# A change to a kernel

A Trainium2 kernel in raw Bass. Each change is traced through the code before it is run; then its result is given, and at the end why.

## The inputs

From the reference program:

~~~python
kernel_name = 'mk_xattn_seq_d1_seqx_r4_6362f5'
~~~

The reference program's inputs, by name, type and shape:

~~~text
x: float32 [16, 112, 320]
ctx_768: float32 [16, 375, 192]
L0_xattn_n1_g: float32 [320]
L0_xattn_n1_b: float32 [320]
L0_xattn_q1: float32 [320, 320]
L0_xattn_k1: float32 [320, 320]
L0_xattn_v1: float32 [320, 320]
L0_xattn_o1_w: float32 [320, 320]
L0_xattn_o1_b: float32 [320]
L0_xattn_n2_g: float32 [320]
L0_xattn_n2_b: float32 [320]
L0_xattn_q2: float32 [320, 320]
L0_xattn_k2: float32 [192, 320]
L0_xattn_v2: float32 [192, 320]
L0_xattn_o2_w: float32 [320, 320]
L0_xattn_o2_b: float32 [320]
L0_xattn_n3_g: float32 [320]
L0_xattn_n3_b: float32 [320]
L0_xattn_ff_w1: float32 [320, 2560]
L0_xattn_ff_b1: float32 [2560]
L0_xattn_ff_w2: float32 [1280, 320]
L0_xattn_ff_b2: float32 [320]
~~~

## The kernel

This version passes the check below. Parts that the changes do not touch are left out, as marked.

~~~python
from contextlib import ExitStack
import concourse.bass as bass
from concourse import mybir
ALU = mybir.AluOpType
ACT = mybir.ActivationFunctionType
AX = mybir.AxisListType
F32 = mybir.dt.float32
F32R = mybir.dt.float32r
BF16 = mybir.dt.bfloat16
B, N, D = 16, 112, 320
H, DH = 20, 16
CTX, J = 192, 375
# ... lines 13 to 15 left out
T = 2 * N
HG = H // 4
JT, JW = 3, J // 3
KT = 3
FT = F // 128
STACK = 6 * DH
VW = DH + 1
EPS = 1e-05
SCALE = DH ** -0.5
# ... lines 25 to 29 left out
def r32(ap):
    return ap.bitcast(F32R)
class Signal:
    def __init__(self, ctx, nc, name, per, lead=1):
        self.sem = ctx.enter_context(nc.semaphore(name))
        self.per, self.lead = per, lead
    def at(self, p, k):
        if isinstance(p, tuple):
            p, offset = p
            k += offset * self.per
        return p * self.per + (k + self.lead)
# ... lines 41 to 46 left out
class Ring:
    def __init__(self, ctx, nc, name, banks, parts):
        self.ready = Signal(ctx, nc, name + "_ready", 0)
        self.used = [Signal(ctx, nc, f"{name}_used{i}", 0) for i in range(len(banks))]
# ... lines 51 to 56 left out
    def number(self, at, name, every=1):
# ... lines 58 to 61 left out
    def slot(self, at, name):
        start, names, _ = self.parts[at[0]]
        return (start + names.index(name)) % len(self.banks)
    def bank(self, at, name):
        return self.banks[self.slot(at, name)]
    def wait_free(self, eng, at, name):
        u = self.used[self.slot(at, name)]
        eng.wait_ge(u.sem, self.number(at, name, len(self.banks)) + u.lead)
    def wait_used(self, eng, at, name):
        u = self.used[self.slot(at, name)]
        eng.wait_ge(u.sem, self.number(at, name, len(self.banks)) + (1 + u.lead))
    def wait_ready(self, eng, at, name):
        eng.wait_ge(self.ready.sem, self.number(at, name) + (1 + self.ready.lead))
    def release(self, ins, at, name):
        ins.then_inc(self.used[self.slot(at, name)].sem, 1)
def build(nc, x, ctx_t, q1, k1, v1, o1, q2, k2, v2, o2, w1, w2, ln_cols, b1_cols, bias_rows, ident, out):
    top = ExitStack()
    with top:
# ... lines 80 to 86 left out
        def sbt(ctx, name, shape, dt=F32):
            return ctx.enter_context(nc.sbuf_tensor(name, shape, dt))
        ps = top.enter_context(nc.psum_tensor("ps", [128, 8, 512], F32))
        eye = sbt(top, "eye", [128, 128])
        lnc = sbt(top, "lnc", [128, 3, KT, 2])
# ... lines 92 to 127 left out
        def split_lo(eng, W, chunks, which):
            for i in which:
# ... lines 130 to 133 left out
                if kind == "d":
                    eng.tensor_tensor(r32(w[:, 1:4:2, c]), raw[:, 0:2, 0:n], w[:, 0:3:2, c], ALU.subtract)
                    ins = eng.tensor_tensor(r32(w[64:128, 4, c]), raw[64:128, 2, 0:n], w[64:128, 4, c], ALU.subtract)
                elif kind == "c":
                    eng.tensor_tensor(r32(w[:, 1, c]), raw[:, 0, 0:n], w[:, 0, c], ALU.subtract)
                    ins = eng.tensor_tensor(r32(w[64:128, 2, c]), raw[64:128, 1, 0:n], w[64:128, 2, c], ALU.subtract)
                else:
                    flat = raw[:].rearrange("p a b -> p (a b)")[:, 0:n * D].rearrange("p (k m) -> p k m", m=D)
                    ins = eng.tensor_tensor(r32(w[:, c, 1]), flat, w[:, c, 0], ALU.subtract)
# ... lines 143 to 152 left out
        def ln_scale(dve, L, n, p, s, src, batches):
            dve.wait_ge(n.rstd_done.sem, n.rstd_done.at(p, s + 1))
            for b in batches:
                ins = dve.tensor_scalar(L.z[:, b, 0:D], src[:, b, :], n.mv[:, b, 0:1], n.rstd[:, b:b + 1],
                                        ALU.subtract, ALU.mult)
            ins.then_inc(n.z_done.sem, 1)
        def ln_rstd(pool, n, p, s, batches):
            c = slice(batches[0], batches[-1] + 1)
            pool.wait_ge(n.aggr_done.sem, n.aggr_done.at(p, s + 1))
# ... lines 162 to 207 stand in the diff
            st = L.stored[u % len(L.stored)]
            act.wait_ge(st.sem, st.at(p, stored))
            act.copy(L.parts[u % len(L.stored)][0:rows, 0, 0:cols], ps[0:rows, L.dense.bank(at, use), 0:cols])\
               .then_inc(L.part0.sem, 1)
        def part_second(act, L, p, at, u, use, rows, cols, stored):
            L.dense.wait_used(act, at, use)
# ... lines 214 to 221 left out
        def parts_dve(dve, L, p, at, units):
            for u, use, rows, cols, _ in units:
                dve.wait_ge(L.part0.sem, L.part0.at(p, u + 1))
                dve.wait_ge(L.part2.sem, L.part2.at(p, u + 1 - len(L.stored)))
                slot = u % len(L.stored)
                ins = dve.tensor_tensor(L.rest[slot][0:rows, 0:cols], ps[0:rows, L.dense.bank(at, use), 0:cols],
                                        L.parts[slot][0:rows, 0, 0:cols], ALU.subtract)
                L.dense.release(ins, at, use)
        def parts_pool(pool, L, p, units):
            for u, _, rows, cols, _ in units:
                pool.wait_ge(L.part1.sem, L.part1.at(p, u + 1))
                slot = u % len(L.stored)
                pool.tensor_tensor(L.parts[slot][0:rows, 2, 0:cols], L.rest[slot][0:rows, 0:cols],
                                   L.parts[slot][0:rows, 1, 0:cols], ALU.subtract).then_inc(L.part2.sem, 1)
        def store_parts(sp, L, p, u, rows, tiles, cols, dst):
            slot = u % len(L.stored)
            sp.wait_ge(L.part2.sem, L.part2.at(p, u + 1))
            for c in range(3):
                src = L.parts[slot][0:rows, c, 0:tiles * cols]
                if tiles > 1:
                    src = src.rearrange("p (m t) -> p m t", m=tiles)
# ... lines 243 to 245 left out
                sp.dma_start(d, src).then_inc(L.stored[slot].sem, 16)
        def load_stack(sp, stack, parts, src, sem):
            for g, c in enumerate(parts):
                sp.dma_start(stack[DH * g:DH * g + DH], src[c].rearrange("a (h d) t -> d (a h) t", d=DH)).then_inc(sem, 16)
        def max_dve(dve, L, p, m, heads, b, h0, width):
            dve.wait_ge(L.max_ready.sem, L.max_ready.at(p, m + 1))
            src = ps[0:N, L.max_banks[m % len(L.max_banks)], 0:heads * width]
            if heads > 1:
                src = src.rearrange("p (h j) -> p h j", h=heads)
            dve.tensor_reduce(L.mx[:, b, h0:h0 + heads], src, AX.X, ALU.max).then_inc(L.max_used.sem, 1)
        def negmax_dve(dve, L, p, b, m_done):
            dve.wait_ge(L.max_used.sem, L.max_used.at(p, m_done))
            dve.tensor_scalar(L.nm_hi[:, b, :], L.mx[:, b, :], -1.0, None, ALU.mult).then_inc(L.nm_hi_done.sem, 1)
            dve.wait_ge(L.nm_hi_done.sem, L.nm_hi_done.at(p, b + 1))
# ... lines 260 to 284 stand in the diff
            if hg == 0 and jt == 0:
                pe.wait_ge(L.nmrow_loaded[b].sem, L.nmrow_loaded[b].at(p, 32))
            pe.wait_ge(L.exp_done.sem, L.exp_done.at(p, i + 1 - len(L.st_banks)))
            for hh in range(4):
                k0 = keys_at + jt * keys
                mm = pe.matmul(ps[0:keys, L.st_banks[i % len(L.st_banks)], hh * N:hh * N + N], ks[0:STACK + 2, 4 * hg + hh, k0:k0 + keys],
                               L.qs[0:STACK + 2, 4 * hg + hh, b * N:b * N + N], start=True, stop=True)
            mm.then_inc(L.st_ready.sem, 1)
        def exp_act(act, L, p, g, tiles, keys):
            act.wait_ge(L.pv_done.sem, L.pv_done.at(p, g - 1))
            for jt in range(tiles):
                i = g * tiles + jt
                act.wait_ge(L.st_ready.sem, L.st_ready.at(p, i + 1))
                act.activation(L.probs[0:keys, i % (2 * tiles), :], ps[0:keys, L.st_banks[i % len(L.st_banks)], 0:4 * N], ACT.Exp,
                               scale=SCALE).then_inc(L.exp_done.sem, 1)
        def values_pe(pe, L, p, i, values, tiles, keys):
# ... lines 301 to 304 left out
            for hh in range(4):
                h = 4 * (g % HG) + hh
                mm = pe.matmul(ps[32 * hh:32 * hh + VW, L.pv_banks[g % len(L.pv_banks)], 0:N], values[0:keys, jt, h * VW:(h + 1) * VW],
                               L.probs[0:keys, i % (2 * tiles), hh * N:hh * N + N], start=jt == 0, stop=jt == tiles - 1)
            if jt == tiles - 1:
                mm.then_inc(L.pv_done.sem, 1)
        def values_act(act, L, p, g):
            b, hg = divmod(g, HG)
            act.wait_ge(L.pv_done.sem, L.pv_done.at(p, g + 1))
            act.copy(L.ot[:, b, hg * N:hg * N + N], ps[:, L.pv_banks[g % len(L.pv_banks)], 0:N]).then_inc(L.ot_done.sem, 1)
        def tail_turn(pe, L, p, b, at):
            pe.wait_ge(L.ot_done.sem, L.ot_done.at(p, HG * (b + 1)))
            for use, groups in ((f"t{b}a", range(4)), (f"t{b}b", range(4, HG))):
                L.dense.wait_free(pe, at, use)
                for i, hg in enumerate(groups):
                    mm = pe.transpose(ps[0:N, L.dense.bank(at, use), 128 * i:128 * i + 128], L.ot[:, b, hg * N:hg * N + N], eye[:, :])
                mm.then_inc(L.dense.ready.sem, 1)
        def tail_divide(dve, L, p, b, at):
            for half, (use, h0, heads) in enumerate([(f"t{b}a", 0, 16), (f"t{b}b", 16, 4)]):
                L.dense.wait_ready(dve, at, use)
                src = ps[0:N, L.dense.bank(at, use), 0:heads * 32].rearrange("p (h c) -> p h c", c=32)
                dve.reciprocal(L.rsum[:, h0:h0 + heads], src[:, :, DH]).then_inc(L.rsum_done.sem, 1)
                dve.wait_ge(L.rsum_done.sem, L.rsum_done.at(p, 2 * b + half + 1))
                ins = dve.tensor_tensor(L.on[:, h0 * DH:(h0 + heads) * DH].rearrange("p (h d) -> p h d", d=DH), src[:, :, 0:DH],
                                        L.rsum[:, h0:h0 + heads].unsqueeze(2).broadcast_to([N, heads, DH]), ALU.mult)
                L.dense.release(ins, at, use)
        def tail_return(pe, L, b, at):
            use = f"t{b}c"
            L.dense.wait_free(pe, at, use)
            L.dense.wait_used(pe, at, f"t{b}b")
            for kt in range(KT):
                rows = min(128, D - 128 * kt)
                mm = pe.transpose(ps[0:rows, L.dense.bank(at, use), kt * N:kt * N + N], L.on[:, 128 * kt:128 * kt + rows], eye[0:N, 0:N])
            mm.then_inc(L.dense.ready.sem, 1)
        def tail_hi(act, L, p, b, at):
            L.dense.wait_ready(act, at, f"t{b}c")
            bank = L.dense.bank(at, f"t{b}c")
# ... lines 342 to 345 left out
        def tail_lo(dve, L, p, b, at):
            dve.wait_ge(L.on_hi.sem, L.on_hi.at(p, b + 1))
            bank = L.dense.bank(at, f"t{b}c")
            dve.tensor_tensor(r32(L.onT[:, 1:4:2, :]), ps[:, bank, 0:2 * N].rearrange("p (k t) -> p k t", k=2),
                              L.onT[:, 0:3:2, :], ALU.subtract)
            ins = dve.tensor_tensor(r32(L.onT[0:64, 5, :]), ps[0:64, bank, 2 * N:3 * N], L.onT[0:64, 4, :], ALU.subtract)
# ... lines 352 to 355 left out
        def tail_add(dve, L, p, b, at):
            L.dense.wait_ready(dve, at, f"o{b}")
            dve.wait_ge(L.xb_done.sem, L.xb_done.at(p, 1))
            ins = dve.tensor_tensor(L.xo[:, b], ps[0:N, L.dense.bank(at, f"o{b}"), 0:D], L.xb[:, b], ALU.add)
            L.dense.release(ins, at, f"o{b}")
        def rows_product(pe, L, at, use, xT, c0, tokens, w, w0, passes):
            L.dense.wait_free(pe, at, use)
            for i, (xs, ws, rows) in enumerate(passes):
                mm = pe.matmul(ps[0:tokens, L.dense.bank(at, use), 0:D], r32(xT[0:rows, xs, c0:c0 + tokens]),
                               r32(w[0:rows, ws, w0:w0 + D]), start=i == 0, stop=i == len(passes) - 1)
            mm.then_inc(L.dense.ready.sem, 1)
        def cols_product(pe, L, at, use, xT, w, blocks, passes):
            L.dense.wait_free(pe, at, use)
            width = xT.shape[2]
            for j, (w0, m) in enumerate(blocks):
                for i, (xs, ws, rows) in enumerate(passes):
                    mm = pe.matmul(ps[0:m, L.dense.bank(at, use), j * width:j * width + width], r32(w[0:rows, ws, w0:w0 + m]),
                                   r32(xT[0:rows, xs, :]), start=i == 0, stop=i == len(passes) - 1)
            mm.then_inc(L.dense.ready.sem, 1)
        def common(ctx, tag, dense_parts, parts_per, slots, slot_stores, maxima, banks, tiles, part_cols):
            L = Loop()
            L.signals = []
            def sig(name, per, lead=1):
# ... lines 379 to 385 stand in the diff
                n.stats_done = sig(name + "stats_done", calls)
                n.aggr_done = sig(name + "aggr_done", calls)
# ... lines 388 to 394 stand in the diff
                n.ve = sbt(ctx, tag + name + "ve", [N, 2])
                n.rstd = sbt(ctx, tag + name + "rstd", [N, 2])
                return n
            L.sig, L.norm = sig, norm
            L.st_banks, L.max_banks, L.pv_banks, dense_banks = banks
# ... lines 400 to 446 left out
        def load_x(sp, L, n, before, src):
            if before is not None:
                sp.wait_ge(n.z_done.sem, n.z_done.at(before, 1))
            sp.dma_start(L.x[:], src.rearrange("b n d -> n b d")).then_inc(L.x_loaded.sem, 16)
        def load_xb(sp, L, src):
            sp.dma_start(L.xb[:], src.rearrange("b n d -> n b d")).then_inc(L.xb_loaded.sem, 16)
        def bias_add(pool, L, p, row):
            pool.wait_ge(L.xb_loaded.sem, L.xb_loaded.at(p, 16))
            pool.tensor_tensor(L.xb[:], L.xb[:], brow[:, row:row + 1, :].broadcast_to([N, 2, D]), ALU.add).then_inc(L.xb_done.sem, 1)
# ... lines 456 to 460 left out
        wf1 = sbt(top, "wf1", [128, 5, 2 * F])
# ... lines 462 to 474 stand in the diff
            wkv = sbt(ctx, "wkv", [128, 3, 2 * D])
            wvo = sbt(ctx, "wvo", [128, 5, 2 * D])
            chunks = [("d", [(q1, 0, D), (k1, D, D)], wqk, 0, 2 * D),
                      ("d", [(v1, 0, D), (o1, D, D)], wvo, 0, 2 * D),
# ... lines 479 to 504 left out
            with nc.Block() as block:
                @block.sync
                def _(sp):
                    load_x(sp, L, ln1, None, x[0:2])
                    for dst, src in ((eye, ident), (lnc, ln_cols), (b1c, b1_cols), (brow, bias_rows)):
# ... lines 510 to 512 left out
                        sp.dma_start(d, src).then_inc(const_loaded.sem, 16)
# ... lines 514 to 523 left out
                    def load_stacks(row):
                        load_stack(sp, L.qs, Q_PARTS, [qk_scr[bass.ds(row, 1), c, 0:D] for c in range(3)], stack_loaded.sem)
# ... lines 526 to 542 left out
                    wait_stored(0, 48)
                    load_stacks(0)
# ... lines 545 to 550 stand in the diff
                            sp.wait_ge(ctx_lo.sem, ctx_lo.at(p, 2))
                            load_ctx(ctx_t[bass.ds(2 * p + 2, 1)])
# ... lines 553 to 555 left out
                        store_values(at, 1, 2 * p + 1)
                        if at[0] == "loop":
# ... lines 558 to 568 stand in the diff
                            store_values(at, 0, 2 * p + 2)
                            sp.wait_ge(L.st_ready.sem, L.st_ready.at(p, 2 * HG))
# ... lines 571 to 584 left out
                        sp.wait_ge(s.sem, s.at(PAIRS, 0))
# ... lines 586 to 592 stand in the diff
                        blocks = ([(0, 128), (128, 128)], [(256, 128), (384, 128)], [(512, 128)])[i]
                        cols_product(pe, L, at, f"qk{i}", L.hT, wqk, blocks, PASSES_D)
                    def stage_v(at, b):
                        rows_product(pe, L, at, f"v{b}", L.hT, b * N, N, wvo, 0, PASSES_D)
                    def context(p, at, b, i):
                        if i == 0:
                            pe.wait_ge(ctx_lo.sem, ctx_lo.at(p, b + 1))
                        if i < KT:
                            cols_product(pe, L, at, CONTEXT[b][i], ctxT, wkv, [(128 * i, min(128, D - 128 * i))], PASSES_C)
# ... lines 602 to 614 stand in the diff
                    pe.wait_ge(W.lo.sem, 1)
                    for i in range(3):
                        stage_qk(0, ("pro", 0), i)
# ... lines 618 to 625 left out
                    def body(p, at):
# ... lines 627 to 630 left out
                            context(p, at, 1, i)
# ... lines 632 to 642 stand in the diff
                        pe.wait_ge(ks_ones.sem, 1)
                        for g in range(2 * HG):
                            scores_pe(pe, L, p, g, ks, 1, N, (g // HG) * N)
                            if 2 <= g <= 4 and stage:
                                context((p, 1), at, 0, g + 1)
# ... lines 648 to 671 left out
                def _(act):
                    def context_hi(p, b):
                        act.wait_ge(ctx_loaded.sem, ctx_loaded.at(p, 48 * (b + 1)))
                        act.copy(r32(ctxT[:, 0:3:2, :]), ctxr[:, :, :]).then_inc(ctx_hi.sem, 1)
# ... lines 676 to 682 left out
                    def stage_values(at, b):
                        L.dense.wait_ready(act, at, f"v{b}")
                        ins = act.copy(va[:, b].rearrange("p (h c) -> p h c", c=VW)[:, :, 0:DH],
                                       ps[0:N, L.dense.bank(at, f"v{b}"), 0:D].rearrange("p (h d) -> p h d", d=DH))
                        L.dense.release(ins, at, f"v{b}")
# ... lines 688 to 694 stand in the diff
                    for b in range(2):
                        stage_values(("pro", 0), b)
                    parts_act(act, L, 0, ("pro", 0), units_k2[0])
                    context_values(0, ("pro", 0), 0, range(JT))
                    context_hi(0, 1)
                    parts_act(act, L, 0, ("pro", 0), units_k2[1][:2])
# ... lines 701 to 707 stand in the diff
                            context_hi((p, 1), 0)
# ... lines 709 to 741 left out
                def _(dve):
# ... lines 743 to 745 left out
                    dve.wait_ge(L.x_loaded.sem, L.x_loaded.at(0, 16))
# ... lines 747 to 753 stand in the diff
                    ln_stats(dve, L, ln1, 1, 0, L.x, range(2))
                    parts_dve(dve, L, 0, ("pro", 0), units_k2[0])
                    ln_scale(dve, L, ln1, 1, 0, L.x, range(2))
                    parts_dve(dve, L, 0, ("pro", 0), units_k2[1][:2])
                    dve.memset(ks[STACK:STACK + 2], 1.0).then_inc(ks_ones.sem, 1)
# ... lines 759 to 773 stand in the diff
                        else:
                            split_lo(dve, W, chunks, REST[:2])
                        if far:
                            dve.wait_ge(L.x_loaded.sem, L.x_loaded.at((p, 2), 16))
                            ln_stats(dve, L, ln1, (p, 2), 0, L.x, range(2))
# ... lines 779 to 791 left out
                        tail_lo(dve, L, p, 1, at)
# ... lines 793 to 798 stand in the diff
                            split_lo(dve, W, chunks, [i])
# ... lines 800 to 805 left out
                def _(pool):
# ... lines 807 to 812 left out
                    def context_lo(p, b):
                        pool.wait_ge(ctx_hi.sem, ctx_hi.at(p, b + 1))
                        pool.tensor_tensor(r32(ctxT[:, 1, :]), ctxr[:, 0, :], ctxT[:, 0, :], ALU.subtract)
# ... lines 816 to 822 stand in the diff
                    parts_pool(pool, L, 0, units_k2[0])
                    context_lo(0, 1)
                    parts_pool(pool, L, 0, units_k2[1][:2])
# ... lines 826 to 832 stand in the diff
                            parts_pool(pool, L, (p, 1), units_qk)
# ... lines 834 to 844 left out
        with ExitStack() as ctx:
            BODY = ["f0", "f1", "f2", "f3", "nm0", "f4", "f5", "f6", "nm1", "f7", "h0", "h1", "t0a", "t0b", "q0", "t0c", "q1",
                    "o0", "f8", "t1a", "t1b", "t1c", "o1", "f9", "g0", "g1"]
            STAGE = ["h0", "h1", "q0", "q1"]
# ... lines 849 to 854 left out
            BK_ACC = 2
# ... lines 856 to 859 left out
            UR = 5
# ... lines 861 to 885 left out
            with nc.Block() as block:
                @block.sync
                def _(sp):
# ... lines 889 to 896 left out
                    def load_q(s, row):
                        for st in L.stored:
                            sp.wait_ge(st.sem, st.at(s, 48))
                        load_stack(sp, L.qs, Q_PARTS, [q2_scr[bass.ds(row, 1), c] for c in range(3)], q_loaded.sem)
# ... lines 901 to 909 left out
                    load_q(0, 0)
# ... lines 911 to 918 stand in the diff
                            sp.wait_ge(L.pv_done.sem, L.pv_done.at(p, HG))
# ... lines 920 to 934 left out
                def _(pe):
                    def head_max(p, heads):
                        for m in heads:
                            b, h = divmod(m, H)
                            if m == H:
                                pe.wait_ge(k_loaded[1].sem, k_loaded[1].at(p, 96))
# ... lines 941 to 946 stand in the diff
                            for n, (xs, ws, rows) in enumerate(PASSES_D):
                                mm = pe.matmul(ps[:, L.dense.bank(at, f"f{i}"), j * T:j * T + T],
                                               r32(wf1[0:rows, ws, j * F + 128 * i:j * F + 128 * i + 128]),
                                               r32(h3T[0:rows, xs, :]), start=n == 0, stop=n == len(PASSES_D) - 1)
                        mm.then_inc(L.dense.ready.sem, 1)
                    def feed_down(q, t):
# ... lines 953 to 955 left out
                        for b in range(2):
                            for n, (us, ws) in enumerate([(0, 0), (1, 0), (0, 1)]):
                                mm = pe.matmul(ps[0:N, BK_ACC + b, 0:D], r32(uT[:, t % UR, us, b * N:b * N + N]),
                                               r32(wf2[:, t, ws, :]), start=t == 0 and n == 0, stop=t == FT - 1 and n == 2)
                        mm.then_inc(acc_ready.sem, 1)
# ... lines 961 to 971 left out
                    for i in range(2):
                        stage_q(0, ("pro", 0), i)
                    def body(p, at, fed, stage):
                        q = before(p)
                        pe.wait_ge(q_loaded.sem, q_loaded.at(p, 96))
                        pe.wait_ge(k_loaded[0].sem, k_loaded[0].at(p, 96))
# ... lines 978 to 991 stand in the diff
                        else:
# ... lines 993 to 1036 left out
                def _(act):
                    def gelu(q, at, i):
# ... lines 1039 to 1041 left out
                        act.activation(gl[:, i % 2, :], ps[:, L.dense.bank(at, f"f{i}"), T:2 * T], ACT.Gelu,
                                       bias=b1c[:, FT + i:FT + i + 1]).then_inc(gelu_done.sem, 1)
                    def upper(q, at, i):
                        L.dense.wait_used(act, at, f"f{i}")
                        act.wait_ge(acc_ready.sem, acc_ready.at(q, i + 1 - UR))
                        act.copy(r32(uT[:, i % UR, 0, :]), uf[:, i % 2, :]).then_inc(u_hi.sem, 1)
# ... lines 1048 to 1053 left out
                    def body(p, at, fed, stage):
# ... lines 1055 to 1080 left out
                        ln_hi(act, L, ln3, at, ("g0", "g1"), h3T)
# ... lines 1082 to 1084 left out
                    upper(PAIRS - 1, ("epi", PAIRS), FT - 1)
# ... lines 1086 to 1091 stand in the diff
                        ins = dve.scalar_tensor_tensor(out=uf[:, i % 2, :], in0=ps[:, L.dense.bank(at, f"f{i}"), 0:T],
                                                       scalar=b1c[:, i:i + 1], in1=gl[:, i % 2, :], op0=ALU.add, op1=ALU.mult)
                        L.dense.release(ins, at, f"f{i}")
                    def add_out(q):
                        dve.wait_ge(acc_ready.sem, acc_ready.at(q, FT))
                        dve.wait_ge(x3b_done.sem, x3b_done.at(q, 1))
                        for b in range(2):
                            dve.tensor_tensor(x3b[:, b], ps[0:N, BK_ACC + b, 0:D], x3b[:, b], ALU.add).then_inc(acc_used.sem, 1)
# ... lines 1100 to 1107 left out
                    def body(p, at, fed, stage):
                        q = before(p)
                        for i in range(EARLY + 1):
                            if i == 4:
# ... lines 1112 to 1123 stand in the diff
                            dve.wait_ge(L.x_loaded.sem, L.x_loaded.at((p, 1), 16))
                            ln_stats(dve, L, ln2, (p, 1), 0, L.x, range(2))
                            ln_scale(dve, L, ln2, (p, 1), 0, L.x, range(2))
                            ln_whole(dve, L, ln2, (p, 1), at, ("h0", "h1"))
# ... lines 1128 to 1156 left out
                def _(pool):
                    def residual(q, last):
                        pool.wait_ge(out_stored.sem, out_stored.at(last, 16))
                        pool.tensor_tensor(x3b[:], L.xo[:], brow[:, 2:3, :].broadcast_to([N, 2, D]), ALU.add).then_inc(x3b_done.sem, 1)
                    def lower(q, tiles):
                        for i in tiles:
                            pool.wait_ge(u_hi.sem, u_hi.at(q, i + 1))
                            pool.tensor_tensor(r32(uT[:, i % UR, 1, :]), uf[:, i % 2, :], uT[:, i % UR, 0, :],
                                               ALU.subtract).then_inc(u_lo.sem, 1)
# ... lines 1166 to 1169 left out
                    for b in range(2):
                        pool.memset(kc[b][STACK:STACK + 2], 1.0).then_inc(ones_done.sem, 1)
# ... lines 1172 to 1218 left out
~~~

## The check

Each version is built for the chip and then run in the instruction-level simulator with its race detector on. The run must end, and the outputs must be finite and agree with the reference within bounds. A version can fail by a data race, a semaphore race, a deadlock, NaN or inf, wrong values, a read of memory that it has not written, or a refusal by the build. The simulator fills memory that was never written with NaN and refuses most reads of bytes that still belong to an earlier tile.

## Change 1, to the kernel above

~~~diff
--- before.py
+++ after.py
@@ -162,46 +162,44 @@
             pool.tensor_tensor(n.ve[:, c], n.mv[:, c, 1], epsc[:, c], ALU.add).then_inc(n.var_done.sem, 1)
             pool.wait_ge(n.var_done.sem, n.var_done.at(p, s + 1))
             pool.tensor_tensor(n.rstd[:, c], n.ve[:, c], neghalf[:, c], ALU.pow).then_inc(n.rstd_done.sem, 1)
+        def turned(uses):
+            return list(zip(uses, [(0, 1), (2,)] if len(uses) == 2 else [(0,), (1,), (2,)]))
         def ln_turn(pe, L, n, p, at, uses):
             pe.wait_ge(n.z_done.sem, n.z_done.at(p, n.z_done.per))
-            for use, tiles in zip(uses, [(0, 1), (2,)]):
+            for use, tiles in turned(uses):
                 L.dense.wait_free(pe, at, use)
+                for i, kt in enumerate(tiles):
+                    for b in range(2):
+                        c = i * T + b * N
+                        mm = pe.transpose(ps[:, L.dense.bank(at, use), c:c + N], L.z[:, b, 128 * kt:128 * kt + 128], eye[0:N, 0:N])
+                mm.then_inc(L.dense.ready.sem, 1)
+        def ln_hi(act, L, n, at, uses, hT, which=None):
+            for use, tiles in turned(uses) if which is None else [turned(uses)[i] for i in which]:
+                L.dense.wait_ready(act, at, use)
                 bank = L.dense.bank(at, use)
-                for kt in tiles:
-                    for b in range(2):
-                        c = (kt % 2) * T + b * N
-                        mm = pe.transpose(ps[:, bank, c:c + N], L.z[:, b, 128 * kt:128 * kt + 128], eye[0:N, 0:N])
-                mm.then_inc(L.dense.ready.sem, 1)
-        def ln_hi(act, L, n, at, uses, hT, halves=range(2)):
-            if 0 in halves:
-                L.dense.wait_ready(act, at, uses[0])
-                bank = L.dense.bank(at, uses[0])
-                for kt in range(2):
-                    ins = act.activation(r32(hT[:, 2 * kt, :]), ps[:, bank, kt * T:kt * T + T], ACT.Identity,
-                                         scale=lnc[:, n.norm, kt, 0:1], bias=lnc[:, n.norm, kt, 1:2])
-                ins.then_inc(n.h_hi.sem, 1)
-            if 1 in halves:
-                L.dense.wait_ready(act, at, uses[1])
-                bank = L.dense.bank(at, uses[1])
-                for half in range(2):
-                    ins = act.activation(r32(hT[64 * half:64 * half + 64, 4, :]), ps[0:64, bank, 0:T], ACT.Identity,
-                                         scale=lnc[0:64, n.norm, 2, 0:1], bias=lnc[0:64, n.norm, 2, 1:2])
+                for i, kt in enumerate(tiles):
+                    if kt < 2:
+                        ins = act.activation(r32(hT[:, 2 * kt, :]), ps[:, bank, i * T:i * T + T], ACT.Identity,
+                                             scale=lnc[:, n.norm, kt, 0:1], bias=lnc[:, n.norm, kt, 1:2])
+                    else:
+                        for half in range(2):
+                            ins = act.activation(r32(hT[64 * half:64 * half + 64, 4, :]), ps[0:64, bank, 0:T], ACT.Identity,
+                                                 scale=lnc[0:64, n.norm, 2, 0:1], bias=lnc[0:64, n.norm, 2, 1:2])
                 ins.then_inc(n.h_hi.sem, 1)
         def ln_whole(dve, L, n, p, at, uses):
-            for kt in range(KT):
-                rows = min(128, D - 128 * kt)
-                if kt != 1:
-                    dve.wait_ge(n.h_hi.sem, n.h_hi.at(p, 1 + kt // 2))
-                ins = dve.tensor_scalar(L.h[0:rows, kt, :], ps[0:rows, L.dense.bank(at, uses[kt // 2]), (kt % 2) * T:(kt % 2) * T + T],
-                                        lnc[0:rows, n.norm, kt, 0:1], lnc[0:rows, n.norm, kt, 1:2], ALU.mult, ALU.add)
-                if kt:
-                    L.dense.release(ins, at, uses[kt - 1])
+            for u, (use, tiles) in enumerate(turned(uses)):
+                dve.wait_ge(n.h_hi.sem, n.h_hi.at(p, u + 1))
+                for i, kt in enumerate(tiles):
+                    rows = min(128, D - 128 * kt)
+                    ins = dve.tensor_scalar(L.h[0:rows, kt, :], ps[0:rows, L.dense.bank(at, use), i * T:i * T + T],
+                                            lnc[0:rows, n.norm, kt, 0:1], lnc[0:rows, n.norm, kt, 1:2], ALU.mult, ALU.add)
+                L.dense.release(ins, at, use)
         def ln_lo(pool, L, n, at, uses, hT):
-            for kt in range(KT):
-                rows = min(128, D - 128 * kt)
-                if kt != 1:
-                    L.dense.wait_used(pool, at, uses[kt // 2])
-                ins = pool.tensor_tensor(r32(hT[0:rows, 2 * kt + 1, :]), L.h[0:rows, kt, :], hT[0:rows, 2 * kt, :], ALU.subtract)
+            for use, tiles in turned(uses):
+                L.dense.wait_used(pool, at, use)
+                for kt in tiles:
+                    rows = min(128, D - 128 * kt)
+                    ins = pool.tensor_tensor(r32(hT[0:rows, 2 * kt + 1, :]), L.h[0:rows, kt, :], hT[0:rows, 2 * kt, :], ALU.subtract)
             ins.then_inc(n.h_lo.sem, 1)
         def part_first(act, L, p, at, u, use, rows, cols, stored):
             L.dense.wait_ready(act, at, use)
@@ -260,25 +258,19 @@
             dve.tensor_copy(L.nm[:, b, 0:H], L.nm_hi[:, b, :])
             dve.scalar_tensor_tensor(out=L.nm[:, b, H:2 * H], in0=L.mx[:, b, :], scalar=-1.0, in1=L.nm_hi[:, b, :],
                                      op0=ALU.mult, op1=ALU.subtract).then_inc(L.nm_done.sem, 1)
-        def negmax_turn(pe, L, p, at, use, batches):
-            pe.wait_ge(L.nm_done.sem, L.nm_done.at(p, batches[-1] + 1))
-            L.dense.wait_free(pe, at, use)
-            for i, b in enumerate(batches):
-                mm = pe.transpose(ps[:, L.dense.bank(at, use), i * N:i * N + N], L.nm[:, b, :], eye[0:N, 0:N])
-            mm.then_inc(L.dense.ready.sem, 1)
-        def negmax_rows(dve, L, p, at, use, batches):
-            L.dense.wait_ready(dve, at, use)
-            for b in batches:
-                dve.wait_ge(L.nmrow_loaded[b].sem, L.nmrow_loaded[b].at(p, 0))
-            src = ps[0:2 * H, L.dense.bank(at, use), 0:len(batches) * N].rearrange("p (b t) -> p b t", t=N)
-            ins = dve.tensor_copy(L.nmrow[:, batches[0]:batches[-1] + 1, :], src)
-            L.dense.release(ins, at, use)
-        def negmax_send(sp, L, at, use, batches):
-            L.dense.wait_used(sp, at, use)
-            for b in batches:
-                for i in range(2):
-                    sp.dma_start(L.qs[STACK + i:STACK + i + 1, :, b * N:b * N + N], L.nmrow[i * H:i * H + H, b, :])\
-                      .then_inc(L.nmrow_loaded[b].sem, 16)
+        def negmax_turn(pe, L, p, b, bank, wait_free, ready):
+            pe.wait_ge(L.nm_done.sem, L.nm_done.at(p, b + 1))
+            wait_free(pe)
+            pe.transpose(ps[:, bank, 0:N], L.nm[:, b, :], eye[0:N, 0:N]).then_inc(ready.sem, 1)
+        def negmax_rows(dve, L, p, b, bank, wait_ready, used):
+            wait_ready(dve)
+            dve.wait_ge(L.nmrow_loaded[b].sem, L.nmrow_loaded[b].at(p, 0))
+            dve.tensor_copy(L.nmrow[:, b, :], ps[0:2 * H, bank, 0:N]).then_inc(used.sem, 1)
+        def negmax_send(sp, L, b, wait_used):
+            wait_used(sp)
+            for i in range(2):
+                sp.dma_start(L.qs[STACK + i:STACK + i + 1, :, b * N:b * N + N], L.nmrow[i * H:i * H + H, b, :])\
+                  .then_inc(L.nmrow_loaded[b].sem, 16)
         def scores_pe(pe, L, p, i, ks, tiles, keys, keys_at):
             g, jt = divmod(i, tiles)
             b, hg = divmod(g, HG)
@@ -379,7 +371,7 @@
                 s = Signal(ctx, nc, f"{tag}_{name}", per, lead)
                 L.signals.append(s)
                 return s
-            def norm(number, calls):
+            def norm(number, calls, uses=2):
                 n = Norm()
                 n.norm = number
                 name = f"ln{number}_"
@@ -388,7 +380,7 @@
                 n.var_done = sig(name + "var_done", calls)
                 n.rstd_done = sig(name + "rstd_done", calls)
                 n.z_done = sig(name + "z_done", calls)
-                n.h_hi = sig(name + "h_hi", 2)
+                n.h_hi = sig(name + "h_hi", uses)
                 n.h_lo = sig(name + "h_lo", 1)
                 n.stats = sbt(ctx, tag + name + "stats", [N, 2, 6])
                 n.mv = sbt(ctx, tag + name + "mv", [N, 2, 2])
@@ -462,13 +454,19 @@
         wf2 = sbt(top, "wf2", [128, FT, 2, D])
         with ExitStack() as ctx:
             CONTEXT = [[f"c{b}{kind}{m}" for kind in "kv" for m in range(3)] for b in range(2)]
-            BODY = ["h0", "h1", "c1k2", "c1v0", "c1v1", "c1v2", "qk0", "qk1", "qk2", "c0k0", "nm", "c0k1", "c0k2", "c0v0",
+            BODY = ["h0", "h1", "h2", "c1k2", "c1v0", "c1v1", "c1v2", "qk0", "qk1", "qk2", "c0k0", "c0k1", "c0k2", "c0v0",
                     "c0v1", "c0v2", "t0a", "t0b", "v0", "t0c", "o0", "t1a", "t1b", "v1", "c1k0", "t1c", "c1k1", "o1"]
-            STAGE = ["h0", "h1", "qk0", "qk1", "qk2", "v0", "v1"] + CONTEXT[0] + CONTEXT[1][0:2]
+            STAGE = ["h0", "h1", "h2", "qk0", "qk1", "qk2", "v0", "v1"] + CONTEXT[0] + CONTEXT[1][0:2]
             L = common(ctx, "a", [("pro", STAGE, 0, 1), ("loop", BODY, 0, PAIRS - 2),
                                   ("late", BODY, PAIRS - 2, 1), ("last", [n for n in BODY if n not in STAGE], PAIRS - 1, 1)],
-                       9, 3, 16 * 9, 2 * HG, ((0, 1), (2, 3, 0, 1), (2, 3), (4, 5, 6, 7)), 1, 2 * T)
-            ln1 = L.norm(0, 1)
+                       9, 3, 16 * 9, 2 * HG + 2, ((0, 1), (2, 3, 0, 1), (2, 3), (4, 5, 6, 7)), 1, 2 * T)
+            ln1 = L.norm(0, 1, 3)
+            TURN = HG + 1
+            turn_slot = (TURN + 1, 2 * HG + 1)
+            def max_slot(g):
+                return g + (g > TURN)
+            def turn_bank(b):
+                return L.max_banks[turn_slot[b] % len(L.max_banks)]
             raw_rest = overlay("raw_rest", (0,))
             wqk = sbt(ctx, "wqk", [128, 5, 2 * D])
             raw_rest += overlay("raw_rest", (1,))
@@ -545,6 +543,8 @@
                     store_keys(0, 0, range(3), 0)
                     store_values(("pro", 0), 0, 0)
                     store_keys(0, 1, range(2), 1)
+                    def send(p, b):
+                        negmax_send(sp, L, b, lambda e: e.wait_ge(L.max_used.sem, L.max_used.at(p, turn_slot[b] + 1)))
                     def body(p, at):
                         stage = at[0] != "last"
                         if stage:
@@ -558,11 +558,12 @@
                             load_x(sp, L, ln1, (p, 1), x[bass.ds(2 * p + 4, 2)])
                         if not stage:
                             load_weights(sp, W, chunks, REST[1:2])
+                        send(p, 0)
                         if stage:
                             sp.wait_ge(ctx_lo.sem, ctx_lo.at((p, 1), 1))
                             load_ctx(ctx_t[bass.ds(2 * p + 3, 1)])
                             store_qk((p, 1), p + 1, range(2))
-                        negmax_send(sp, L, at, "nm", range(2))
+                        send(p, 1)
                         if stage:
                             store_qk((p, 1), p + 1, range(2, 3))
                             store_keys((p, 1), 0, range(3), 2 * p + 2)
@@ -586,7 +587,7 @@
                 @block.tensor
                 def _(pe):
                     def stage_norm(s, at):
-                        ln_turn(pe, L, ln1, s, at, ("h0", "h1"))
+                        ln_turn(pe, L, ln1, s, at, ("h0", "h1", "h2"))
                     def stage_qk(s, at, i):
                         if i == 0:
                             pe.wait_ge(ln1.h_lo.sem, ln1.h_lo.at(s, 1))
@@ -602,13 +603,16 @@
                         else:
                             rows_product(pe, L, at, CONTEXT[b][i], ctxT, (i - KT) * JW, JW, wkv, D, PASSES_C)
                     def group_max(p, g):
-                        b, hg = divmod(g, HG)
-                        pe.wait_ge(L.max_used.sem, L.max_used.at(p, g - len(L.max_banks) + 1))
+                        (b, hg), m = divmod(g, HG), max_slot(g)
+                        pe.wait_ge(L.max_used.sem, L.max_used.at(p, m - len(L.max_banks) + 1))
                         for hh in range(4):
                             t = slice(b * N, b * N + N)
-                            mm = pe.matmul(ps[0:N, L.max_banks[g % len(L.max_banks)], hh * N:hh * N + N], L.qs[0:STACK, 4 * hg + hh, t],
+                            mm = pe.matmul(ps[0:N, L.max_banks[m % len(L.max_banks)], hh * N:hh * N + N], L.qs[0:STACK, 4 * hg + hh, t],
                                            ks[0:STACK, 4 * hg + hh, t], start=True, stop=True)
                         mm.then_inc(L.max_ready.sem, 1)
+                    def turn(p, b):
+                        k = turn_slot[b] - len(L.max_banks) + 1
+                        negmax_turn(pe, L, p, b, turn_bank(b), lambda e: e.wait_ge(L.max_used.sem, L.max_used.at(p, k)), L.max_ready)
                     pe.wait_ge(const_loaded.sem, 64)
                     pe.wait_ge(init_done.sem, 1)
                     stage_norm(0, ("pro", 0))
@@ -632,11 +636,13 @@
                         pe.wait_ge(stack_loaded.sem, stack_loaded.at(p, stack_loaded.per))
                         for g in range(2 * HG):
                             group_max(p, g)
+                            if g == TURN:
+                                turn(p, 0)
                             if stage and g in (3, 5, 7):
                                 stage_qk((p, 1), at, (g - 3) // 2)
                         if stage:
                             context((p, 1), at, 0, 0)
-                        negmax_turn(pe, L, p, at, "nm", range(2))
+                        turn(p, 1)
                         if stage:
                             for i in range(1, 3):
                                 context((p, 1), at, 0, i)
@@ -688,7 +694,7 @@
                     act.wait_ge(const_loaded.sem, 64)
                     act.wait_ge(init_done.sem, 1)
                     split_hi(act, act.copy, W, chunks, range(1))
-                    ln_hi(act, L, ln1, ("pro", 0), ("h0", "h1"), L.hT)
+                    ln_hi(act, L, ln1, ("pro", 0), ("h0", "h1", "h2"), L.hT)
                     split_hi(act, act.copy, W, chunks, range(1, 3))
                     context_hi(0, 0)
                     parts_act(act, L, 0, ("pro", 0), units_qk)
@@ -701,7 +707,7 @@
                     def body(p, at):
                         stage = at[0] != "last"
                         if stage:
-                            ln_hi(act, L, ln1, at, ("h0", "h1"), L.hT)
+                            ln_hi(act, L, ln1, at, ("h0", "h1", "h2"), L.hT)
                         parts_act(act, L, p, at, units_k2[1][2:])
                         context_values(p, at, 1, range(JT))
                         if stage:
@@ -747,7 +753,7 @@
                     ln_stats(dve, L, ln1, 0, 0, L.x, range(2))
                     ln_scale(dve, L, ln1, 0, 0, L.x, range(2))
                     split_lo(dve, W, chunks, range(1))
-                    ln_whole(dve, L, ln1, 0, ("pro", 0), ("h0", "h1"))
+                    ln_whole(dve, L, ln1, 0, ("pro", 0), ("h0", "h1", "h2"))
                     split_lo(dve, W, chunks, range(1, 3))
                     parts_dve(dve, L, 0, ("pro", 0), units_qk)
                     dve.wait_ge(L.x_loaded.sem, L.x_loaded.at(1, 16))
@@ -759,15 +765,17 @@
                     def body(p, at):
                         stage, far = at[0] != "last", at[0] == "loop"
                         if stage:
-                            ln_whole(dve, L, ln1, (p, 1), at, ("h0", "h1"))
+                            ln_whole(dve, L, ln1, (p, 1), at, ("h0", "h1", "h2"))
                         parts_dve(dve, L, p, at, units_k2[1][2:])
                         for g in range(2 * HG):
-                            max_dve(dve, L, p, g, 4, g // HG, 4 * (g % HG), N)
+                            max_dve(dve, L, p, max_slot(g), 4, g // HG, 4 * (g % HG), N)
                             if g % HG == HG - 1:
-                                negmax_dve(dve, L, p, g // HG, g + 1)
+                                negmax_dve(dve, L, p, g // HG, max_slot(g) + 1)
+                            if g == TURN:
+                                rows(p, 0)
                             if stage and g in (5, 7):
                                 parts_dve(dve, L, (p, 1), at, [units_qk[(g - 5) // 2]])
-                        negmax_rows(dve, L, p, at, "nm", range(2))
+                        rows(p, 1)
                         if stage:
                             parts_dve(dve, L, (p, 1), at, units_qk[2:])
                             parts_dve(dve, L, (p, 1), at, units_k2[0])
@@ -793,6 +801,9 @@
                         if stage:
                             parts_dve(dve, L, (p, 1), at, units_k2[1][1:2])
                         tail_add(dve, L, p, 1, at)
+                    def rows(p, b):
+                        m = turn_slot[b]
+                        negmax_rows(dve, L, p, b, turn_bank(b), lambda e: e.wait_ge(L.max_ready.sem, L.max_ready.at(p, m + 1)), L.max_used)
                     def split(which):
                         for i in which:
                             split_hi(dve, dve.tensor_copy, W, chunks, [i])
@@ -816,7 +827,7 @@
                         pool.tensor_tensor(r32(ctxT[0:64, 3, :]), ctxr[0:64, 1, :], ctxT[0:64, 2, :], ALU.subtract)\
                             .then_inc(ctx_lo.sem, 1)
                     ln_rstd(pool, ln1, 0, 0, range(2))
-                    ln_lo(pool, L, ln1, ("pro", 0), ("h0", "h1"), L.hT)
+                    ln_lo(pool, L, ln1, ("pro", 0), ("h0", "h1", "h2"), L.hT)
                     context_lo(0, 0)
                     parts_pool(pool, L, 0, units_qk)
                     ln_rstd(pool, ln1, 1, 0, range(2))
@@ -826,7 +837,7 @@
                     def body(p, at):
                         stage = at[0] != "last"
                         if stage:
-                            ln_lo(pool, L, ln1, at, ("h0", "h1"), L.hT)
+                            ln_lo(pool, L, ln1, at, ("h0", "h1", "h2"), L.hT)
                         parts_pool(pool, L, p, units_k2[1][2:])
                         if stage:
                             context_lo((p, 1), 0)
@@ -911,8 +922,8 @@
                     def body(p, at, feed, stage):
                         if stage:
                             load_x(sp, L, ln2, p, x1_scr[bass.ds(2 * p + 2, 2)])
-                        negmax_send(sp, L, at, "nm0", range(1))
-                        negmax_send(sp, L, at, "nm1", range(1, 2))
+                        for b in range(2):
+                            negmax_send(sp, L, b, lambda e: L.dense.wait_used(e, at, f"nm{b}"))
                         if stage:
                             sp.wait_ge(L.st_ready.sem, L.st_ready.at(p, HG * JT))
                             load_keys(0, 2 * p + 2)
@@ -941,6 +952,9 @@
                             pe.wait_ge(L.max_used.sem, L.max_used.at(p, m - len(L.max_banks) + 1))
                             pe.matmul(ps[0:N, L.max_banks[m % len(L.max_banks)], 0:J], L.qs[0:STACK, h, b * N:b * N + N],
                                       kc[b][0:STACK, h, 0:J], start=True, stop=True).then_inc(L.max_ready.sem, 1)
+                    def turn(p, at, b):
+                        use = f"nm{b}"
+                        negmax_turn(pe, L, p, b, L.dense.bank(at, use), lambda e: L.dense.wait_free(e, at, use), L.dense.ready)
                     def feed_up(at, i):
                         L.dense.wait_free(pe, at, f"f{i}")
                         for j in range(2):
@@ -978,14 +992,14 @@
                         for i in range(EARLY + 1):
                             head_max(p, heads_before(i))
                             if i == 4:
-                                negmax_turn(pe, L, p, at, "nm0", range(1))
+                                turn(p, at, 0)
                             if fed:
                                 if i == 0:
                                     pe.wait_ge(ln3.h_lo.sem, ln3.h_lo.at(q, 1))
                                 feed_up(at, i)
                                 if 2 <= i < EARLY:
                                     feed_down(q, i - 2)
-                        negmax_turn(pe, L, p, at, "nm1", range(1, 2))
+                        turn(p, at, 1)
                         if fed:
                             feed_down(q, EARLY - 2)
                             feed(q, at, EARLY + 1)
@@ -1086,6 +1100,10 @@
                 @block.vector
                 def _(dve):
                     begin(dve, L)
+                    def rows(p, at, b):
+                        use = f"nm{b}"
+                        negmax_rows(dve, L, p, b, L.dense.bank(at, use), lambda e: L.dense.wait_ready(e, at, use),
+                                    L.dense.used[L.dense.slot(at, use)])
                     def gate(q, at, i):
                         dve.wait_ge(gelu_done.sem, gelu_done.at(q, i + 1))
                         dve.wait_ge(u_lo.sem, u_lo.at(q, i - 1))
@@ -1112,12 +1130,12 @@
                                 negmax_dve(dve, L, p, 0, H)
                             head_max(p, heads_before(i))
                             if i == 4:
-                                negmax_rows(dve, L, p, at, "nm0", range(1))
+                                rows(p, at, 0)
                             if i == EARLY:
                                 negmax_dve(dve, L, p, 1, 2 * H)
                             if fed:
                                 gate(q, at, i)
-                        negmax_rows(dve, L, p, at, "nm1", range(1, 2))
+                        rows(p, at, 1)
                         if fed:
                             gate(q, at, EARLY + 1)
                         if stage:
~~~

### Trace

1. The hunks in order.
- LN helpers: `turned` maps two uses to tiles (0,1),(2) or three uses to (0),(1),(2). PSUM columns become `i * T`. `h_hi` and dense `used` are counted per use.
- `negmax_turn/rows/send` now take one batch and wait callbacks, and `negmax_turn/rows` also a bank.
- `norm` gains `uses`, which is the per-pair count of `h_hi`.
- First-phase setup: `BODY`/`STAGE` gain "h2" and lose "nm"; maxima per pair go from 10 to 12; `TURN` = 6, `turn_slot` = (7, 11), plus `max_slot` and `turn_bank`.
- SP: `send(p,0)` and `send(p,1)` wait on `max_used`.
- PE: `group_max` numbers by `max_slot`; `turn(p,0)` follows g = 6 and `turn(p,1)` replaces the joint turn.
- ACT, DVE and Pool: three LN uses; DVE calls `rows(p,0)` after g = 6 and `rows(p,1)` after g = 9.
- Second phase: nm0 and nm1 go through wrappers over the dense ring.

2. LN with three uses. PE writes h0, h1 and h2, each at columns 0..223 of its own bank. `ln_hi` takes i = 0 each time and increments `h_hi` once per use, so three times, matching `sig(name + "h_hi", uses)` with `ln1 = L.norm(0, 1, 3)`. `ln_whole` waits for `u + 1` and releases each use. `ln_lo` waits for each release, and its single `h_lo` increment follows kt = 2. With two uses the columns are 0, T and 0, the same as the old `(kt % 2) * T`. The waits and counts agree.

3. Second-phase wrappers. `rows` increments `L.dense.used[slot]` by 1, as `release` did. `turn` increments `dense.ready`. The old `nmrow` slice for one batch held the same bytes as `L.nmrow[:, b, :]`. The lambdas in the SP loop are called inside the same trip, so b is current. The behaviour is unchanged.

4. Slot numbering in the first phase. g = 0..6 gives slots 0..6, turn 0 is slot 7, g = 7..9 gives slots 8..10, and turn 1 is slot 11, for a total of 12. DVE increments `max_used` in that order: maxima 0..6, `rows(p,0)` as the eighth, maxima 8..10, `rows(p,1)` as the twelfth. PE increments `max_ready` in the same order. `negmax_dve` waits for 5 and for `max_slot(9) + 1` = 11. The counts hold.

5. Could the cross waits deadlock? PE `turn(p,0)` needs `nm_done` 1, which DVE gives after g = 4, before g = 5. The DVE parts at g = 5 and g = 7 need qk0 and qk1, which PE issues at g = 3 and g = 5. DVE `rows(p,0)` needs `max_ready` 8, which PE gives before g = 7. PE `turn(p,1)` needs `nm_done` 2, after slot 10. No cycle appears in these lines.

6. Bank reuse within the maxima, with `max_banks` = (2, 3, 0, 1). Slot 7 is bank 1 and waits for 4 used (slot 3, bank 1). Slot 8 is bank 2 and waits for 5. Slot 9 is bank 3 and waits for 6. Slot 10 is bank 0 and waits for 7. Slot 11 is bank 1 and waits for 8, the copy of turn 0. All of these are ordered.

7. Bank reuse by the next user. `st_banks` = (0, 1). Formerly the turned maxima sat in a dense bank, 4 to 7. Now turn 1 sits in bank 1. What guards the first scores?
- Score i = 0 writes bank 0, last read by the maximum of slot 10. PE has already passed `nm_done` 2 in `turn(p,1)`, and DVE gives that only after waiting for `max_used` 11. Ordered.
- Score i = 1 writes bank 1, which DVE `rows(p,1)` reads through `dve.tensor_copy(L.nmrow[:, b, :], ps[0:2 * H, bank, 0:N])`. Its waits: the `nmrow_loaded` wait applies only at `hg == 0 and jt == 0`, so not at g = 1; `exp_done.at(p, i + 1 - 2)` is `at(p, 0)`, which belongs to the pair before.

8. Does the wait at i = 0 cover it? It is `L.nmrow_loaded[0].sem, at(p, 32)`. Formerly one send issued both batches after a single DVE copy of both, so this wait implied the copy had finished. Now `send(p,0)` waits only for `max_used` 8, which is `rows(p,0)`. Those DMAs can land well before `rows(p,1)`. The wait on batch 1's rows comes only at g = 5.

9. Do the context products between `turn(p,1)` and the scores cover it? In `BODY`, qk0, qk1 and qk2 are 7, 8 and 9, c0k0 is 10, c0k1 is 11 and c0k2 is 12. With four dense banks, c0k1 waits for qk0's release and c0k2 for qk1's. DVE releases those at g = 5 and g = 7, before `rows(p,1)`. The first product needing qk2's release, which comes after `rows(p,1)`, is c0v0 (13), issued as `context(..., 0, 3)` at g = 2, after score g = 1. In the "last" body there are no context products at all. `ks_ones` is a one-time increment. The diff hunk ends exactly where the printed `pe.wait_ge(ks_ones.sem, 1)` begins, so no hidden line stands there.

10. Result of steps 7 to 9: PE issues the transpose into bank 1, then scores 0 and 1, with nothing holding the bank 1 matmuls until the DVE copy is done. The transpose output is `ps[:, 1, 0:N]`; score 1 writes `ps[0:112, 1, 0:448]`; DVE reads `ps[0:40, 1, 0:112]`. The bytes overlap. By the Trainium skill on PSUM, a TensorE write and a VectorE read on one bank and quadrant must be ordered by a semaphore, since the chip does not arbitrate.

11. Remaining places. `pv_banks` 2 and 3 were last used by slots 8 and 9, read before `nm_done` 2, so they are ordered. `nmrow[:, 0]` is rewritten after `nmrow_loaded[0].at(p, 0)`. `send(p,0)` writes qs rows 96 and 97 while the maxima read rows 0..95, which are disjoint; the previous pair's scores precede this pair's maxima on PE. DVE's `rows` is defined after `body`, but resolves at call time.

12. Weighing. Deadlock, counts and the LN rewrite hold. The missing order between DVE's read of bank 1 in `rows(p,1)` and PE's score 1 exists in every pair, the first included. Actual values may survive when the copy is quick, but the race detector should report the unordered pair first. The forecast is a data race on PSUM bank 1.

Verdict before the run: it fails with a data race (chance of passing: 5 in 100).

### Result

The version failed with a data race.

~~~text
PsumBankConflict: PSUM bank conflict (core 0): PE WRITE(ps) and the earlier DVE READ(ps) both use PSUM bank 1, partitions 0-31, and nothing orders them: the earlier instruction is DVE instruction #59 and engine PE is only synchronized with DVE instructions through #58.
Prior Instruction I-2489 : DVE TensorCopy wait:S[a_nmrow_loaded1]>=R[DVE_tmp_2455] out=[dt.bfloat16@a_nmrow_set+112:[[224, 40], [1, 112]]] in=[dt.float32@ps_set+512:[[4096, 40], [1, 112]]]  update:S[a_max_used]++1
Current Instruction I-908 :  PE Matmult wait:S[a_exp_done]>=R[PE_tmp_905] out=[dt.float32@ps_set+512:[[4096, 112], [1, 112]]] in=[dt.bfloat16@a_qs_set+896:[[4480, 98], [1, 112]], dt.bfloat16@a_ks_set+896:[[4480, 98], [1, 112]]] start_tensor_calc=True stop_tensor_calc=True tile_size=(128, 128) tile_position=(0, 0) 
~~~

## Trying a fix

Steps 7 to 10 already found this fault. DVE instruction #59 is the `TensorCopy` of `rows(p, 1)` from bank 1; the PE `Matmult` waiting on `a_exp_done` is score 1. PE knows DVE only through #58. A repair must make score 1 wait for the twelfth `max_used` increment.

~~~diff
--- before.py
+++ after.py
@@ -649,4 +649,6 @@
                         pe.wait_ge(ks_ones.sem, 1)
                         for g in range(2 * HG):
+                            if g == 1:
+                                pe.wait_ge(L.max_used.sem, L.max_used.at(p, turn_slot[1] + 1))
                             scores_pe(pe, L, p, g, ks, 1, N, (g // HG) * N)
                             if 2 <= g <= 4 and stage:
~~~

`turn_slot[1] + 1` is 12, the increment carried by the copy, so score 1 and all later scores follow the read of bank 1. Score 0 uses bank 0, already ordered by `nm_done`. PE has issued `turn(p, 1)` before this wait, and DVE needs nothing from score 0 to reach `rows(p, 1)`, so no cycle should arise. No signal count or memory total changes. The main risk is a second fault in left-out lines that this message hid. Chance of passing: 88 in 100.

The patched version passed the check.

The pass confirms that holding score 1 for the twelfth `max_used` increment closes the race, and it shows no second fault behind it; the patched version was not run on a chip. The patch cures the fault. The word "must" before the patch is too strict: a wait for anything ordered after the copy, such as `nmrow_loaded[1]` at 32, would hold score 1 as well. The patch gives up the unordered overlap of score 1, and of the PE work issued behind it, with the copy in `rows(p, 1)`. Score 0 may still run beside that copy, and both separate turns stay.

## Why change 1 failed

The message and the Trainium skill on PSUM give the deciding rule: a TensorE write and a VectorE read of one bank and quadrant need a semaphore, since hardware does not arbitrate. Before the change the turned maxima sat in a dense bank, 4 to 7, and `nm_done` 2 covered the last maxima in banks 0 and 1. A chip that overlaps the two raises `PSUM_COLLISION` or reads wrong data; an early write replaces the maxima.

The trace in hindsight. The forecast of the trace was right. Steps 7 to 9 decided it, and the BODY positions 7 to 13, counted from 0, and the four-bank spacing recount correctly.

Step 1 is false in one clause: only `BODY` loses "nm", since `STAGE` never held it. Nothing in the forecast rests on this.

Step 9 is false in one clause: 'In the "last" body there are no context products at all.' The names kept for "last" include c1k2 and c1v0 to c1v2, and the body prints `context(p, at, 1, i)`. What is absent there is any such product between `turn(p, 1)` and the scores, so the finding stands.

The failing result settles that nothing unprinted orders the pair. The other count and bank checks of steps 2 to 6 and 11 fit the pass of the patched version, which differs by one wait, issued at g = 1.

To carry over. When a result moves into a PSUM bank that a later stage writes, check that this write is ordered after the last read of the new tenant. When one joint send is split into two, check which later waits had relied on it covering both halves.
